# A change to a kernel

A Trainium2 kernel in raw Bass. Each change is traced through the code before it is run; then its result is given, and at the end why.

## The inputs

From the reference program:

~~~python
kernel_name = 'mk_gnn_preln_d1_gnn_r32_934935'
_drawn_inputs = setup_inputs
def setup_inputs(seed: int=0):
    np.random.seed(seed)
    _w = jnp.asarray
    def _rec_inputs():
        import jax
        import jax.numpy as jnp
        _gk = jax.random.key(seed)
        x = -0.0003713 + 1 * jax.random.normal(jax.random.fold_in(_gk, 1), (3125, 128), jnp.float32)
        _s = jax.random.randint(jax.random.fold_in(_gk, 2), (50000,), 0, 3125, jnp.int32)
        _d = jax.random.randint(jax.random.fold_in(_gk, 3), (50000,), 0, 3125, jnp.int32)
        _loop = jnp.arange(3125, dtype=jnp.int32)
        src = jnp.concatenate([_s, _d, _loop])
        dst = jnp.concatenate([_d, _s, _loop])
        _o = jnp.argsort(dst, stable=True)
        src = src[_o]
        dst = dst[_o]
        return (x, src, dst)
    x, src, dst = _rec_inputs()
    def _L0_gnn_setup():
        import jax, jax.numpy as jnp
        import numpy as np
        N_NODES = 3125
        N_EDGES = 18750
        H = 128
        NUM_STEPS = 5
        key = jax.random.key(seed)
        ks = jax.random.split(key, 8)
        s = 0.05
        return {'x': jax.random.normal(ks[0], (N_NODES, H), dtype=jnp.float32), 'edge_index': jax.random.randint(ks[1], (2, N_EDGES), 0, N_NODES, dtype=jnp.int64), 'W_msg': jax.random.normal(ks[2], (H, H), dtype=jnp.float32) * s, 'b_msg': jax.random.normal(ks[3], (H,), dtype=jnp.float32) * s, 'W_ih': jax.random.normal(ks[4], (3 * H, H), dtype=jnp.float32) * s, 'W_hh': jax.random.normal(ks[5], (3 * H, H), dtype=jnp.float32) * s, 'b_ih': jax.random.normal(ks[6], (3 * H,), dtype=jnp.float32) * s, 'b_hh': jax.random.normal(ks[7], (3 * H,), dtype=jnp.float32) * s}
    _L0_gnn_all = _L0_gnn_setup()
    _L0_gnn_in = {k: v for k, v in _L0_gnn_all.items() if k in ('W_msg', 'b_msg', 'W_ih', 'W_hh', 'b_ih', 'b_hh')}
    del _L0_gnn_all
    return {'x': x, 'src': src, 'dst': dst, 'L0_gnn_W_msg': _L0_gnn_in['W_msg'], 'L0_gnn_b_msg': _L0_gnn_in['b_msg'], 'L0_gnn_W_ih': _L0_gnn_in['W_ih'], 'L0_gnn_W_hh': _L0_gnn_in['W_hh'], 'L0_gnn_b_ih': _L0_gnn_in['b_ih'], 'L0_gnn_b_hh': _L0_gnn_in['b_hh']}
def setup_inputs(seed=0):
    import zlib
    import numpy as np
    out = dict(_drawn_inputs(seed))
    spreads = {}
    factors = {}
    for name, (base, spread) in spreads.items():
        noise = np.random.default_rng([zlib.crc32(name.encode()), seed]).standard_normal(out[name].shape)
        drawn = base * np.exp(spread * noise) if base else spread * noise
        out[name] = jnp.asarray(drawn.astype(out[name].dtype))
    for name, factor in factors.items():
        out[name] = (out[name] * factor).astype(out[name].dtype)
    return out
~~~

## The kernel

This version passes the check below. Parts that the changes do not touch are left out, as marked.

~~~python
import concourse.bass as bass
from concourse import mybir
from contextlib import ExitStack
def gnn_gated_recurrent_kernel(nc, x, src, dst, W_msg, b_msg, W_ih, W_hh, b_ih, b_hh, out):
    f32, f16, i32 = mybir.dt.float32, mybir.dt.float16, mybir.dt.int32
    ALU, ACT, AX = mybir.AluOpType, mybir.ActivationFunctionType, mybir.AxisListType
    N, H = x.shape
    E = src.shape[0]
    STEPS = 5
    P = 128
    NCH = (N + P - 1) // P
    LASTP = N - (NCH - 1) * P
    TW = 512
    NT = (N + TW - 1) // TW
    TQ = TW // P
    RS = N + 1
    WIDTH = [min(TW, N - TW * j) for j in range(NT)]
    CHUNKS = [[(k, min(P, N - P * k)) for k in range(TQ * j, min(TQ * j + TQ, NCH))] for j in range(NT)]
    BLK = 5
    NB = N // BLK
    RH = 25
    RL = N // RH
    SW, LW = 128, RL + 1
    CAP = 256
    NS = CAP // P
    BG = 125
    NG = NB // BG
    SEG = 256
    NSMP = E // SEG
    BATCH = 4
    GRP = 25
    NGRP = NB // GRP
    SIZES = [BATCH] * (GRP // BATCH) + [GRP % BATCH]
    BPG = len(SIZES)
    SLOT = [b % 4 for b in range(BPG)]
    PRIOR = [3, 3, 3, 7, 4, 4, 4]
    HI_AFTER = [2 * j + 1 for j in range(NT)]
    assert TQ == 4 and HI_AFTER[-1] < 2 * BPG and 4 * BPG >= NCH
    LATE = 3
    LAG = LATE + 1
    EARLY = 4
    DIV_MUL, DIV_SHIFT = 4195, 19
    assert N == NB * BLK == RH * RL and NB == NG * BG and BLK * RH == 125
    assert all((r * DIV_MUL) >> DIV_SHIFT == r // RL for r in range(N)) and N * DIV_MUL < 2 ** 24
    ET = E // 125
    UN = 3
    assert NGRP % 2 == 1 and (NCH - LATE) % 2 == 0
    assert ET * 125 == E and ET % UN == 0 and STEPS % 2 == 1
    adj_dram = nc.dram_tensor("adj_scratch", [N, N], f16).ap()
    counts_dram = adj_dram.rearrange("(b c) (h l) -> (c h) b l", c=BLK, l=RL)
    msg_dram = nc.dram_tensor("msg_scratch", [N, H], f32).ap()
    with ExitStack() as ctx:
        def sb(name, shape, dt):
            return ctx.enter_context(nc.sbuf_tensor(name, shape, dt))
        def sem(name):
            return ctx.enter_context(nc.semaphore(name))
# ... lines 57 to 75 left out
        flag = sb("flag", [1, 1], i32)
# ... lines 77 to 81 left out
        def carve(n, dt=f32):
            a = early[:, take[0]:take[0] + n]
            take[0] += n
            return a if dt is f32 else a.bitcast(dt)
# ... lines 86 to 112 left out
        OHN = BATCH * NS
# ... lines 114 to 126 left out
        ps = ctx.enter_context(nc.psum_tensor("ps", [P, 8, TW], f32))
        psAgg = [ps[:, 0, :], ps[:, 1, :]]
        psR, psZ, psI, psH, psM = (ps[:, i, :] for i in range(2, 7))
        psX = ps[:, 7, :]
# ... lines 131 to 166 left out
        flag_ready = sem("flag_ready")
        onehots_ready = sem("onehots_ready")
        blocks_done = sem("blocks_done")
        counts_staged = sem("counts_staged")
        stage_written = [sem("stage_written_even"), sem("stage_written_odd")]
        adj_loaded = sem("adj_loaded")
        late_loaded = [sem(f"late_loaded{i}") for i in range(LATE)]
# ... lines 174 to 185 left out
        z_times = sem("z_times")
        h_ready = sem("h_ready")
        msg_done = sem("msg_done")
        msg_hi = sem("msg_hi")
# ... lines 190 to 208 left out
        def past(n):
            return n + 1
        def mpart(par, k, part):
            return par * (NCH * 2 * H) + (k * 2 + part) * H
        @block.sync
        def _(sp):
# ... lines 215 to 227 left out
            def write_counts(g, par):
                sp.wait_ge(counts_staged, BPG * (g + 1))
                sp.sem_inc(sp_turn, 1)
                slot = stage[:, par * GRP * RL:(par + 1) * GRP * RL].rearrange("p (b j) -> p b j", j=RL)
                to = counts_dram[:, bass.ds(g * GRP, GRP), :]
                sp.dma_start(to[0:120], slot[0:120]).then_inc(stage_written[par], 16)
                sp.dma_start(to[120:125], slot[120:125]).then_inc(stage_written[par], 16)
            write_counts(0, 0)
            with sp.Fori(1, NGRP - 1, 2) as g:
                write_counts(g, 1)
                write_counts(g + 1, 0)
            sp.wait_ge(flag_ready, 1)
            fast = sp.value_load(flag[0:1, 0:1], min_val=0, max_val=1)
            with sp.If(fast):
                sp.wait_ge(msgs_moved, STEPS - 1)
                xres = msgs[:, mpart(1, 0, 0):].bitcast(f32).rearrange("p (k f) -> p k f", f=H)
                sp.dma_start(xres[:, 0:NCH - 1, :], x[0:(NCH - 1) * P, :].rearrange("(k p) f -> p k f", p=P)
                             ).then_inc(x_again, 16)
                sp.dma_start(xres[0:LASTP, NCH - 1, :], x[(NCH - 1) * P:N, :]).then_inc(x_again, 16)
                for j in range(NT):
                    sp.wait_ge(out_added, j + 1)
                    k0, n = CHUNKS[j][0][0], len(CHUNKS[j])
                    if WIDTH[j] == TW:
                        sp.dma_start(out[TW * j:TW * (j + 1), :].rearrange("(k p) f -> p k f", p=P),
                                     xres[:, k0:k0 + n, :]).then_inc(out_written, 16)
                    else:
                        sp.dma_start(out[TW * j:N, :], xres[0:LASTP, k0, :]).then_inc(out_written, 16)
                sp.wait_ge(out_written, 16 * NT)
            with sp.Else():
                sp.wait_ge(chunk_summed, NCH - LATE)
                sp.dma_start(g_dst[0:125, :], dst.rearrange("(p t) -> p t", t=ET)).then_inc(g_edges, 16)
                sp.dma_start(g_srci[0:125, :], src.rearrange("(p t) -> p t", t=ET)).then_inc(g_edges, 16)
                node = g_node.rearrange("p (k f) -> p k f", f=H)
                with sp.Fori(0, STEPS) as s:
                    sp.wait_ge(g_node_ready, past(NT * (s + 1)))
                    sp.sem_inc(sp_turn, 1)
                    sp.dma_start(msg_dram[0:(NCH - 1) * P, :].rearrange("(k p) f -> p k f", p=P),
                                 node[:, 0:NCH - 1, :]).then_inc(g_node_written, 16)
                    sp.dma_start(msg_dram[(NCH - 1) * P:N, :], node[0:LASTP, NCH - 1, :]).then_inc(g_node_written, 16)
                sp.wait_ge(agg_done, past(STEPS * NT))
                sp.wait_ge(h_ready, past(STEPS * NT))
                sp.dma_start(node[:, 0:NCH - 1, :], x[0:(NCH - 1) * P, :].rearrange("(k p) f -> p k f", p=P)
                             ).then_inc(x_again, 16)
                sp.dma_start(node[0:LASTP, NCH - 1, :], x[(NCH - 1) * P:N, :]).then_inc(x_again, 16)
                sp.wait_ge(out_added, NT)
                sp.dma_start(out[0:(NCH - 1) * P, :].rearrange("(k p) f -> p k f", p=P),
                             node[:, 0:NCH - 1, :]).then_inc(out_written, 16)
                sp.dma_start(out[(NCH - 1) * P:N, :], node[0:LASTP, NCH - 1, :]).then_inc(out_written, 16)
                sp.wait_ge(out_written, 32)
        @block.gpsimd
        def _(pool):
            pool.iota(blk_i[0:BG, :], pattern=[[BLK * BG, NG]], base=0, channel_multiplier=BLK).then_inc(consts, 1)
            pool.memset(ident[:, :], 0.0).then_inc(consts, 1)
            pool.memset(ones[:, :], 1.0).then_inc(consts, 1)
            pool.memset(ones2[:, :], 1.0).then_inc(consts, 1)
            pool.wait_ge(consts, 4)
            pool.affine_select(out=ident[:, :], in_=ident[:, :], compare_op=ALU.not_equal, fill=1.0, base=0,
                               pattern=[[-1, P]], channel_multiplier=1).then_inc(consts, 1)
# ... lines 286 to 288 left out
            def gather(to, g, offsets, of, done):
                pool.indirect_dma_start(out=to[0:BG, g, :], out_offset=None, in_=flat[of],
                                        in_offset=bass.IndirectOffsetOnAxis(ap=offsets[0:BG, g:g + 1], axis=1)
                                        ).then_inc(done, 16)
# ... lines 293 to 299 left out
            def groups_written(k, par):
                pool.wait_ge(stage_written[0], 16 * k + 32 + 16 * par)
                pool.wait_ge(stage_written[1], 16 * k + 32 - 16 * par)
            def load_chunk(k, par, rows, first=False):
                groups_written(k, par)
                if not first:
                    pool.wait_ge(adj_loaded, 16 * k)
                pool.dma_start(adj[0:rows, bass.ds(k * RS, N)], adj_dram[bass.ds(k * P, rows), :]
                               ).then_inc(adj_loaded, 16)
# ... lines 309 to 314 left out
            load_chunk(NCH - LATE - 1, 1, P)
            pool.wait_ge(flag_ready, 1)
            fast = pool.value_load(flag[0:1, 0:1], min_val=0, max_val=1)
            with pool.If(fast):
                pool.wait_ge(last_cleared, 1)
                for k in range(NCH - LATE, NCH):
                    rows = min(P, N - k * P)
                    groups_written(min(k, NGRP - 2), min(k, NGRP - 2) % 2)
                    pool.dma_start(adj[0:rows, k * RS:k * RS + N], adj_dram[k * P:k * P + rows, :]
                                   ).then_inc(late_loaded[k - NCH], 16)
            with pool.Else():
# ... lines 326 to 329 left out
                with pool.Fori(0, STEPS) as s:
                    pool.wait_ge(g_node_written, 32 * (s + 1))
                    pool.sem_inc(pool_turn, 1)
                    with pool.Fori(0, ET // UN) as u:
                        for i in range(UN):
                            pool.wait_ge(g_index, s * ET + u * UN + (i + 1))
                            pool.sem_inc(pool_turn, 1)
                            pool.indirect_dma_start(
                                out=g_msg[0:125, :], out_offset=None, in_=msg_dram,
                                in_offset=bass.IndirectOffsetOnAxis(ap=g_idx[0:125, :], axis=0)
                            ).then_inc(g_gathered[i], 16)
        @block.vector
        def _(v):
            for started in (n_arg, h_ready, g_node_ready):
                v.sem_inc(started, 1)
            chain = [0]
            def link(ins):
                chain[0] += 1
                ins.then_inc(dv, 1)
                v.wait_ge(dv, chain[0])
# ... lines 350 to 370 left out
            v.wait_ge(dv, chain[0])
            nc.vector.tensor_scalar(lnve, bnmv[:, :, 1], 1e-5, None, ALU.add).then_inc(ln_var, 1)
            v.wait_ge(seg_loaded, 16 * NG)
            link(nc.vector.tensor_copy(seg_f[0:BG], seg_i[0:BG]))
# ... lines 375 to 377 left out
            link(nc.vector.tensor_tensor(start_f[0:BG, :], off_f[0:BG, :], cnt_b[0:BG, :], ALU.add))
            nc.vector.tensor_scalar(start_i[0:BG, :], start_f[0:BG, :], float(E - CAP), None, ALU.min
                                    ).then_inc(fine_off, 1)
            v.wait_ge(ln_sd, 1)
# ... lines 382 to 386 left out
            link(nc.vector.tensor_reduce(bnd[:, 0:1], wnat[:, 0, :], AX.X, ALU.add, apply_absolute_value=True))
            link(nc.vector.tensor_scalar(bcol[:, 7:8].bitcast(i32), bcol[:, 6:7].bitcast(i32), 0x7FFFFFFF, None,
                                         ALU.bitwise_and))
            link(nc.vector.tensor_scalar(bnd[:, 1:2], bnd[:, 0:1], 12.0, 1e-30, ALU.mult, ALU.add))
            link(nc.vector.tensor_tensor(bnd[:, 0:1], bnd[:, 1:2], bcol[:, 7:8], ALU.add))
            link(nc.vector.tensor_scalar(bndi[:, 1:2], bndi[:, 0:1], 0x7F800000, None, ALU.bitwise_and))
            link(nc.vector.tensor_scalar(bndi[:, 2:3], bndi[:, 1:2], 0x7F800000, None, ALU.bitwise_xor))
            link(nc.vector.tensor_scalar(bnd[:, 2:3], bnd[:, 2:3], float(2 ** 13), None, ALU.mult))
            nc.vector.tensor_scalar(wnat[:, 0, :], wnat[:, 0, :], bnd[:, 2:3], None, ALU.mult).then_inc(wm_scaled, 1)
            link(nc.vector.tensor_scalar(bnd[:, 3:4], bnd[:, 1:2], float(2 ** -14), None, ALU.mult))
            link(nc.vector.tensor_tensor(brz[:, :], bcol[:, 0:2], bcol[:, 3:5], ALU.add))
            link(nc.vector.tensor_scalar(bcol[:, 7:8], bcol[:, 6:7], bnd[:, 2:3], None, ALU.mult))
            link(nc.vector.tensor_copy(bhi16[:, :], bcol[:, 7:8]))
            link(nc.vector.tensor_copy(bhl[:, 0:1], bhi16[:, :]))
            nc.vector.tensor_tensor(bhl[:, 1:2], bcol[:, 7:8], bhi16[:, :], ALU.subtract).then_inc(b_split, 1)
            nc.vector.memset(msgs[:, mpart(0, NCH - 1, 0):mpart(0, NCH - 1, 2)], 0.0).then_inc(dv_msg_pad, 1)
            def lo_part(m, par, j, bank=6):
                v.wait_ge(msg_hi, m + 1)
                rows, n, k0 = CHUNKS[j][-1][1], len(CHUNKS[j]), CHUNKS[j][0][0]
                tile = msgs[0:rows, mpart(par, k0, 0):mpart(par, k0 + n, 0)].rearrange("p (k a f) -> p k a f", a=2, f=H)
                nc.vector.tensor_tensor(tile[:, :, 1, :], ps[0:rows, bank, 0:n * H].rearrange("p (k f) -> p k f", f=H),
                                        tile[:, :, 0, :], ALU.subtract).then_inc(msg_lo, 1)
            def edge_keys(g):
                v.wait_ge(win_loaded[g], 32)
                nc.vector.tensor_scalar(rm_i[0:BG, g], src_i[0:BG, g], float(DIV_MUL), None, ALU.mult).then_inc(dv, 1)
                nc.vector.tensor_scalar(cl_f[0:BG, g], dst_i[0:BG, g], blk_f[0:BG, g:g + 1], None, ALU.subtract
                                        ).then_inc(dv, 1)
                chain[0] += 2
                v.wait_ge(dv, chain[0])
                link(nc.vector.tensor_scalar(rh_i[0:BG, g], rm_i[0:BG, g], DIV_SHIFT, None, ALU.logical_shift_right))
                link(nc.vector.scalar_tensor_tensor(out=sk_f[0:BG, g], in0=cl_f[0:BG, g], scalar=float(RH),
                                                    in1=rh_i[0:BG, g], op0=ALU.mult, op1=ALU.add))
                link(nc.vector.tensor_scalar(sc_f[0:BG, g], sk_f[0:BG, g], -1.0, 255.0, ALU.max, ALU.min))
                nc.vector.scalar_tensor_tensor(out=lk_f[0:BG, g], in0=rh_i[0:BG, g], scalar=float(-RL),
                                               in1=src_i[0:BG, g], op0=ALU.mult, op1=ALU.add).then_inc(keys_ready, 1)
                nc.vector.tensor_scalar(seg_f[0:BG, g], cl_f[0:BG, g], float(BLK), None, ALU.is_lt, op1=ALU.add,
                                        accum_out=nlow[0:BG, g:g + 1]).then_inc(dv, 1)
                nc.vector.tensor_scalar(junk[0:BG, 0:CAP], cl_f[0:BG, g], 0.0, None, ALU.is_lt, op1=ALU.add,
                                        accum_out=nhigh[0:BG, g:g + 1]).then_inc(dv, 1)
                chain[0] += 2
            def copy_skey(g):
                v.wait_ge(keyT_ready, g + 1)
                nc.vector.tensor_copy(
                    skey.rearrange("p (b s d) -> p b s d", s=NS, d=2)[:, BG * g:BG * (g + 1)],
                    ps[:, 4, 0:NS * P].rearrange("p (s b d) -> p b s d", s=NS, d=1)[:, 0:BG]
                    .broadcast_to([P, BG, NS, 2])).then_inc(skey_copied, 1)
# ... lines 433 to 437 left out
            v.wait_ge(dv, chain[0])
            link(nc.vector.tensor_tensor(ndiff[:, :], nlow[:, :], nhigh[:, :], ALU.subtract))
            nc.vector.tensor_reduce(nval[:, 0:1], ndiff[:, :], AX.X, ALU.add).then_inc(nval_ready, 1)
            def onehots(b, kcol, prior):
                if prior is not None:
                    v.wait_ge(blocks_done, prior)
                n = SIZES[b] * NS
                for oh, key, w in ((ohS, skey, SW), (ohL, lkey, LW)):
                    k4 = key[:, bass.ds(kcol, n * 2)].rearrange("p (t o d) -> p t o d", o=1, d=2)
                    i4 = iota[:, 0:w].rearrange("p (o j d) -> p o j d", o=1, d=2)
                    shape = [P, n, w // 2, 2]
                    nc.vector.tensor_tensor(oh[SLOT[b]][:, 0:n].rearrange("p t (j d) -> p t j d", d=2),
                                            k4.broadcast_to(shape), i4.broadcast_to(shape), ALU.is_equal
                                            ).then_inc(onehots_ready, 1)
            v.wait_ge(lkey_copied, NG)
            def lo_after(i):
                if i - 2 in HI_AFTER:
                    j = HI_AFTER.index(i - 2)
                    lo_part(j, 0, j, init_bank[j])
            for b in range(BPG):
                onehots(b, b * OHN * 2, b - 3 if b >= 4 else None)
                lo_after(b)
            for b in range(BPG):
                onehots(b, GRP * NS * 2 + b * OHN * 2, BPG + b - PRIOR[b] + 1)
                lo_after(BPG + b)
            lo_after(2 * BPG + 1)
            v.wait_ge(nval_summed, 1)
            nc.vector.tensor_scalar(flag[0:1, 0:1], psX[0:1, 0:1], float(E), None, ALU.is_equal).then_inc(flag_ready, 1)
            with v.Fori(2, NGRP) as g:
                for b in range(BPG):
                    onehots(b, g * (GRP * NS * 2) + b * OHN * 2, g * BPG + (b - PRIOR[b] + 1))
            v.wait_ge(flag_ready, 1)
            fast = v.value_load(flag[0:1, 0:1], min_val=0, max_val=1)
            def gates(g, cols, w):
                v.wait_ge(r_ready, past(g + 1))
                v.wait_ge(n_summed, g + 1)
                v.wait_ge(n_ready, past(g))
                nc.vector.scalar_tensor_tensor(out=tS[:, 0:w], in0=psH[:, 0:w], scalar=bcol[:, 5:6], in1=rS[:, 0:w],
                                               op0=ALU.add, op1=ALU.mult).then_inc(gated, 1)
                v.wait_ge(gated, g + 1)
                nc.vector.tensor_tensor(tS[:, 0:w], psI[:, 0:w], tS[:, 0:w], ALU.add).then_inc(n_arg, 1)
                v.wait_ge(n_ready, past(g + 1))
                h = hT[:, cols:cols + w]
                nc.vector.tensor_tensor(rS[:, 0:w], h, nS[:, 0:w], ALU.subtract).then_inc(h_minus_n, 1)
                v.wait_ge(h_minus_n, g + 1)
                v.wait_ge(z_ready, past(g + 1))
                nc.vector.tensor_tensor(rS[:, 0:w], rS[:, 0:w], zS[:, 0:w], ALU.mult).then_inc(z_times, 1)
                v.wait_ge(z_times, g + 1)
                nc.vector.tensor_tensor(h, rS[:, 0:w], nS[:, 0:w], ALU.add).then_inc(h_ready, 1)
            with v.If(fast):
                v.wait_ge(blocks_done, NGRP * BPG)
                nc.vector.memset(adj[:, (NCH - 1) * RS:NCH * RS], 0.0).then_inc(last_cleared, 1)
                v.wait_ge(stage_written[0], 32 * (NGRP // 2 + 1))
                v.wait_ge(stage_written[1], 32 * (NGRP // 2))
                def move_messages(s):
                    v.wait_ge(agg_done, past(NT * (s + 1)))
                    v.wait_ge(msg_lo, NT * (s + 1) + EARLY)
                    nc.vector.tensor_copy(msgs[:, mpart(0, 0, 0):mpart(0, TQ * EARLY, 0)],
                                          msgs[:, mpart(1, 0, 0):mpart(1, TQ * EARLY, 0)]).then_inc(msgs_moved, 1)
                def first_step():
                    for j in range(EARLY):
                        gates(j, TW * j, TW)
                    lo_part(NT, 1, 0)
                    lo_part(NT + 1, 1, 1)
                    gates(EARLY, TW * EARLY, TW)
                    lo_part(NT + 2, 1, 2)
                    gates(EARLY + 1, TW * (EARLY + 1), TW)
                    lo_part(NT + 3, 1, 3)
                    move_messages(0)
                    lo_part(NT + 4, 0, 4)
                    gates(NT - 1, TW * (NT - 1), WIDTH[NT - 1])
                def step(s, last):
                    g0 = s * NT
                    lo_part(g0 + NT - 2, 0, NT - 2)
                    lo_part(g0 + NT - 1, 0, NT - 1)
                    for j in range(NT):
                        gates(g0 + j, TW * j, WIDTH[j])
                        if last:
                            if j >= 1:
                                add_x(j - 1)
                        elif 1 <= j <= EARLY:
                            lo_part(g0 + NT + j - 1, 1, j - 1)
                            if j == EARLY:
                                move_messages(s)
                        elif j == NT - 2:
                            lo_part(g0 + NT + j - 1, 0, j - 1)
                    if last:
                        add_x(NT - 1)
                xres = msgs[:, mpart(1, 0, 0):].bitcast(f32).rearrange("p (k f) -> p k f", f=H)
                def add_x(j):
                    v.wait_ge(outT_done, j + 1)
                    if j == 0:
                        v.wait_ge(x_again, 32)
                    rows, n, k0 = CHUNKS[j][-1][1], len(CHUNKS[j]), CHUNKS[j][0][0]
                    nc.vector.tensor_tensor(xres[0:rows, k0:k0 + n, :],
                                            psM[0:rows, 0:n * H].rearrange("p (k f) -> p k f", f=H),
                                            xres[0:rows, k0:k0 + n, :], ALU.add).then_inc(out_added, 1)
# ... lines 535 to 538 left out
            with v.Else():
# ... lines 540 to 544 left out
                with v.Fori(0, STEPS) as s:
# ... lines 546 to 552 left out
                    with v.Fori(0, ET) as t:
                        v.wait_ge(g_tile_done, past(s * ET + t))
                        nc.vector.tensor_copy(g_idx[0:125, :], g_dst[0:125, bass.ds(t, 1)]).then_inc(g_index, 1)
                        nc.vector.tensor_scalar(g_one[0:125, :], g_iota[0:125, :], g_src[0:125, bass.ds(t, 1)], None,
                                                ALU.is_equal).then_inc(g_onehot, 1)
                    v.wait_ge(agg_done, past(NT * (s + 1)))
                    for j in range(NT):
                        nc.vector.tensor_scalar(g_agg[:, TW * j:TW * j + WIDTH[j]], ps[:, j, 0:WIDTH[j]], invs, None,
                                                ALU.mult).then_inc(g_copied, 1)
                    for j in range(NT):
                        gates(s * NT + j, TW * j, WIDTH[j])
                v.wait_ge(x_again, 32)
                for j in range(NT):
# ... lines 566 to 571 left out
        def _(act):
# ... lines 573 to 586 left out
            nc.scalar.activation(bm2[:, :], ps[0:2, 1, 3 * P:4 * P], ACT.Copy).then_inc(wT_copied, 1)
            def hi_part(m, par, j, bank=6):
                act.wait_ge(msg_done, m + 1)
                rows, n, k0 = CHUNKS[j][-1][1], len(CHUNKS[j]), CHUNKS[j][0][0]
                tile = msgs[0:rows, mpart(par, k0, 0):mpart(par, k0 + n, 0)].rearrange("p (k a f) -> p k a f", a=2, f=H)
                nc.scalar.activation(tile[:, :, 0, :], ps[0:rows, bank, 0:n * H].rearrange("p (k f) -> p k f", f=H),
                                     ACT.Copy).then_inc(msg_hi, 1)
            def copy_lkey(g):
                act.wait_ge(keyT_ready, g + 1)
                nc.scalar.activation(
                    lkey.rearrange("p (b s d) -> p b s d", s=NS, d=2)[:, BG * g:BG * (g + 1)],
                    ps[:, 5, 0:NS * P].rearrange("p (s b d) -> p b s d", s=NS, d=1)[:, 0:BG]
                    .broadcast_to([P, BG, NS, 2]), ACT.Copy).then_inc(lkey_copied, 1)
            copy_lkey(0)
            copy_lkey(1)
            for j in range(NT):
                act.wait_ge(xT_ready, j + 1)
                nc.scalar.activation(hT[:, TW * j:TW * j + WIDTH[j]], ps[:, 2 + j % 2, 0:WIDTH[j]], ACT.Copy
                                     ).then_inc(h0_ready, 1)
            for g in range(2, NG):
                copy_lkey(g)
            act.wait_ge(dv_msg_pad, 1)
            def stage_batch(b, par, ready, free=None):
                act.wait_ge(blocks_done, ready)
                if b == 0 and free is not None:
                    act.wait_ge(stage_written[par], free)
                col = (par * GRP + b * BATCH) * RL
                nc.scalar.activation(stage[0:125, col:col + SIZES[b] * RL].rearrange("p (b j) -> p b j", j=RL),
                                     blkps[SLOT[b]][0:125, 0:SIZES[b], 0:RL], ACT.Copy).then_inc(counts_staged, 1)
            for g in range(2):
                for b in range(BPG):
                    stage_batch(b, g, g * BPG + b + 1)
                    if g * BPG + b in HI_AFTER:
                        j = HI_AFTER.index(g * BPG + b)
                        hi_part(j, 0, j, init_bank[j])
            for b in range(BPG):
                stage_batch(b, 0, 2 * BPG + b + 1, 32)
            with act.Fori(3, NGRP - 1, 2) as g:
                for b in range(BPG):
                    stage_batch(b, 1, g * BPG + b + 1, 16 * (g - 1))
                for b in range(BPG):
                    stage_batch(b, 0, g * BPG + BPG + b + 1, 16 * (g + 1))
            act.wait_ge(flag_ready, 1)
            fast = act.value_load(flag[0:1, 0:1], min_val=0, max_val=1)
            def gates(g, w):
                act.wait_ge(r_summed, g + 1)
                act.wait_ge(h_ready, past(g))
                nc.scalar.activation(rS[:, 0:w], psR[:, 0:w], ACT.Sigmoid, bias=brz[:, 0:1]).then_inc(r_ready, 1)
                act.wait_ge(z_summed, past(g + 1))
                nc.scalar.activation(zS[:, 0:w], psZ[:, 0:w], ACT.Sigmoid, bias=brz[:, 1:2]).then_inc(z_ready, 1)
                act.wait_ge(n_arg, past(g + 1))
                nc.scalar.activation(nS[:, 0:w], tS[:, 0:w], ACT.Tanh, bias=bcol[:, 2:3]).then_inc(n_ready, 1)
            with act.If(fast):
                def evac(g, w, bank):
                    act.wait_ge(agg_done, past(g + 1))
                    act.wait_ge(z_summed, past(g))
                    nc.scalar.activation(aggT[:, 0:w], bank[:, 0:w], ACT.Identity, scale=invs
                                         ).then_inc(aggT_ready, 1)
                act.wait_ge(stage_written[0], 32 * (NGRP // 2 + 1))
                act.wait_ge(stage_written[1], 32 * (NGRP // 2))
                def first_step():
                    for j in range(EARLY):
                        evac(j, TW, acc0[j])
                        gates(j, TW)
                    evac(EARLY, TW, psAgg[0])
                    hi_part(NT, 1, 0)
                    hi_part(NT + 1, 1, 1)
                    gates(EARLY, TW)
                    evac(EARLY + 1, TW, psAgg[1])
                    hi_part(NT + 2, 1, 2)
                    gates(EARLY + 1, TW)
                    evac(NT - 1, WIDTH[NT - 1], psAgg[0])
                    hi_part(NT + 3, 1, 3)
                    hi_part(NT + 4, 0, 4)
                    gates(NT - 1, WIDTH[NT - 1])
                def step(s, last):
                    g0 = s * NT
                    hi_part(g0 + NT - 2, 0, NT - 2)
                    hi_part(g0 + NT - 1, 0, NT - 1)
                    evac(g0, TW, psAgg[0])
                    for j in range(NT):
                        if j < NT - 1:
                            evac(g0 + j + 1, WIDTH[j + 1], psAgg[(j + 1) % 2])
                        gates(g0 + j, WIDTH[j])
                        if not last and 1 <= j < NT - 1:
                            hi_part(g0 + NT + j - 1, 1 if j <= EARLY else 0, j - 1)
                first_step()
                with act.Fori(1, STEPS - 1) as s:
                    step(s, False)
                step(STEPS - 1, True)
            with act.Else():
                with act.Fori(0, STEPS) as s:
                    for j in range(NT):
                        gates(s * NT + j, WIDTH[j])
        @block.tensor
        def _(pe):
            for started in (z_summed, agg_done, g_tile_done):
                pe.sem_inc(started, 1)
            pe.wait_ge(smp_conv, 1)
            pe.wait_ge(consts, 6)
            nc.tensor.matmul(psX[0:BG, 0:NSMP], ones[0:1, 0:BG], smp_f[0:1, :], start=True, stop=True
                             ).then_inc(smp_spread, 1)
            pe.wait_ge(wm_scaled, 1)
# ... lines 690 to 694 left out
            def node_product(chunks, bank=6):
                for k, rows in chunks:
                    to = ps[0:rows, bank, (k % TQ) * H:(k % TQ + 1) * H]
                    nc.tensor.matmul(to, hT[:, P * k:P * k + rows], WmT[:, :], start=True, stop=False)
                    last = nc.tensor.matmul(to, ones2[0:2, 0:rows], bm2[0:2, :], start=False, stop=True)
                return last
            def edge_key_transposes(g):
                pe.wait_ge(keys_ready, g + 1)
                if g >= 1:
                    pe.wait_ge(skey_copied, g)
                    pe.wait_ge(lkey_copied, g)
                for bank, key in ((4, sc_f), (5, lk_f)):
                    for t in range(NS):
                        last = nc.tensor.transpose(ps[:, bank, t * P:t * P + BG], key[0:BG, g, t * P:(t + 1) * P],
                                                   ident[0:BG, 0:BG])
                last.then_inc(keyT_ready, 1)
            edge_key_transposes(0)
            edge_key_transposes(1)
            for j in range(NT):
# ... lines 714 to 716 left out
                for k, rows in CHUNKS[j]:
                    last = nc.tensor.transpose(ps[:, 2 + j % 2, (k % TQ) * P:(k % TQ) * P + rows], xs[0:rows, k, :],
                                               ident[0:rows, 0:rows])
                last.then_inc(xT_ready, 1)
            for g in range(2, NG):
                edge_key_transposes(g)
            pe.wait_ge(nval_ready, 1)
            nc.tensor.matmul(psX[0:1, 0:1], nval[0:BG, 0:1], onecol[0:BG, 0:1], start=True, stop=True
                             ).then_inc(nval_summed, 1)
            pe.wait_ge(wT_copied, 4)
# ... lines 727 to 729 left out
            def count_blocks(b, ready, free):
                pe.wait_ge(onehots_ready, ready)
                if free is not None:
                    pe.wait_ge(counts_staged, free)
                for i in range(SIZES[b]):
                    for t in range(NS):
                        last = nc.tensor.matmul(blkps[SLOT[b]][:, i, 0:RL], ohS[SLOT[b]][:, i * NS + t, :],
                                                ohL[SLOT[b]][:, i * NS + t, 0:RL], start=(t == 0), stop=(t == NS - 1),
                                                skip_group_check=True)
                last.then_inc(blocks_done, 1)
            def count_group(g, beside=lambda b: None):
                for b in range(BPG):
                    if isinstance(g, int) and g == 0:
                        count_blocks(b, 2 * (b + 1), b - 3 if b >= 4 else None)
                    else:
                        count_blocks(b, g * (2 * BPG) + 2 * (b + 1), g * BPG + (b - PRIOR[b] + 1))
                    beside(b)
            def first_messages(g):
                def beside(b):
                    i = g * BPG + b
                    j = i // 2
                    if i % 2 == 0 and j >= 3:
                        pe.wait_ge(msg_lo, j - 2)
                    two = [c for c in CHUNKS[j] if c[0] in (2 * i, 2 * i + 1)]
                    if two:
                        last = node_product(two, init_bank[j])
                        if two[-1] == CHUNKS[j][-1]:
                            last.then_inc(msg_done, 1)
                return beside
            EARLY_SUMS = [(part, j) for part in range(2) for j in range(EARLY)]
            def sum_chunk(k, which, start=False):
                for part, j in which:
                    last = nc.tensor.matmul(acc0[j], msgs[:, bass.ds(mpart(0, k, part), H)],
                                            adj[:, bass.ds(k * RS + TW * j, TW)], start=start and part == 0,
                                            stop=False, skip_group_check=True)
                if which[-1] == EARLY_SUMS[-1]:
                    last.then_inc(chunk_summed, 1)
            def early_sums(k, start=False):
                def beside(b):
                    if b == 0:
                        pe.wait_ge(adj_loaded, 16 * k + 16)
                    sum_chunk(k, EARLY_SUMS[b:b + 1] if b < BPG - 1 else EARLY_SUMS[b:], start)
                return beside
            count_group(0, first_messages(0))
            count_group(1, first_messages(1))
            with pe.Fori(2, LAG) as g:
                count_group(g)
            pe.wait_ge(flag_ready, 1)
            pe.wait_ge(msg_lo, NT)
            count_group(LAG, early_sums(0, start=True))
            with pe.Fori(LAG + 1, NGRP) as g:
                count_group(g, early_sums(g - LAG))
            for k in range(NGRP - LAG, NCH - LATE):
                pe.wait_ge(adj_loaded, 16 * (k + 1))
                sum_chunk(k, EARLY_SUMS)
            fast = pe.value_load(flag[0:1, 0:1], min_val=0, max_val=1)
            def gru_products(g, j, src_agg):
                w = WIDTH[j]
                h = hT[:, TW * j:TW * j + w]
                pe.wait_ge(r_ready, past(g))
                nc.tensor.matmul(psR[:, 0:w], WhhT[:, 0, :], h, start=True, stop=False)
                nc.tensor.matmul(psR[:, 0:w], WihT[:, 0, :], src_agg, start=False, stop=True).then_inc(r_summed, 1)
                pe.wait_ge(n_arg, past(g))
                nc.tensor.matmul(psH[:, 0:w], WhhT[:, 2, :], h, start=True, stop=True)
                nc.tensor.matmul(psI[:, 0:w], WihT[:, 2, :], src_agg, start=True, stop=True).then_inc(n_summed, 1)
                pe.wait_ge(z_ready, past(g))
                nc.tensor.matmul(psZ[:, 0:w], WhhT[:, 1, :], h, start=True, stop=False)
                nc.tensor.matmul(psZ[:, 0:w], WihT[:, 1, :], src_agg, start=False, stop=True).then_inc(z_summed, 1)
            def out_transpose(j):
                for k, rows in CHUNKS[j]:
                    last = nc.tensor.transpose(psM[0:rows, (k % TQ) * H:(k % TQ + 1) * H], hT[:, P * k:P * k + rows],
                                               ident[:, :])
                last.then_inc(outT_done, 1)
            with pe.If(fast):
                def messages(m, j):
                    pe.wait_ge(msg_hi, m)
                    pe.wait_ge(msg_lo, m)
                    node_product(CHUNKS[j]).then_inc(msg_done, 1)
                def aggregate(j, k0, k1, waits={}):
                    w = WIDTH[j]
                    for k in range(k0, k1):
                        if k in waits:
                            pe.wait_ge(msg_lo, waits[k])
                        for part in range(2):
                            last = nc.tensor.matmul(psAgg[j % 2][:, 0:w], msgs[:, mpart(0, k, part):mpart(0, k, part) + H],
                                                    adj[:, k * RS + TW * j:k * RS + TW * j + w],
                                                    start=(k == 0 and part == 0), stop=(k == NCH - 1 and part == 1))
                    if k1 == NCH:
                        last.then_inc(agg_done, 1)
                def gru(g, j):
                    pe.wait_ge(aggT_ready, past(g + 1))
                    gru_products(g, j, aggT[:, 0:WIDTH[j]])
                def first_step():
                    for j in range(EARLY):
                        for k in range(NCH - LATE, NCH):
                            if j == 0:
                                pe.wait_ge(late_loaded[k - NCH], 16)
                            for part in range(2):
                                last = nc.tensor.matmul(acc0[j], msgs[:, mpart(0, k, part):mpart(0, k, part) + H],
                                                        adj[:, k * RS + TW * j:k * RS + TW * (j + 1)], start=False,
                                                        stop=(k == NCH - 1 and part == 1), skip_group_check=True)
                        last.then_inc(agg_done, 1)
                    gru(0, 0)
                    aggregate(EARLY, 0, NCH)
                    gru(1, 1)
                    aggregate(EARLY + 1, 0, NCH)
                    gru(2, 2)
                    gru(3, 3)
                    pe.wait_ge(aggT_ready, past(EARLY + 1))
                    aggregate(NT - 1, 0, NCH)
                    pe.wait_ge(h_ready, past(2))
                    messages(NT, 0)
                    messages(NT + 1, 1)
                    gru(4, 4)
                    pe.wait_ge(h_ready, past(3))
                    messages(NT + 2, 2)
                    gru(5, 5)
                    pe.wait_ge(h_ready, past(5))
                    messages(NT + 3, 3)
                    messages(NT + 4, 4)
                    gru(6, 6)
                def step(s, last):
                    g0 = s * NT
                    K0 = TQ * (NT - 2)
                    pe.wait_ge(aggT_ready, past(g0))
                    pe.wait_ge(msgs_moved, s)
                    aggregate(0, 0, K0, {TQ * EARLY: g0 + EARLY + 1})
                    pe.wait_ge(h_ready, past(g0))
                    messages(g0 + NT - 2, NT - 2)
                    messages(g0 + NT - 1, NT - 1)
                    aggregate(0, K0, NCH, {K0: g0 + NT - 1, K0 + TQ: g0 + NT})
                    for j in range(NT):
                        if j < NT - 1:
                            if j >= 1:
                                pe.wait_ge(aggT_ready, past(g0 + j))
                            aggregate(j + 1, 0, NCH)
                        gru(g0 + j, j)
                        if 1 <= j < NT - 1:
                            pe.wait_ge(h_ready, past(g0 + j))
                            if last:
                                if j >= 2:
                                    pe.wait_ge(out_added, j - 1)
                                out_transpose(j - 1)
                            else:
                                messages(g0 + NT + j - 1, j - 1)
                first_step()
                with pe.Fori(1, STEPS - 1) as s:
                    step(s, False)
                step(STEPS - 1, True)
                for j in range(NT - 2, NT):
                    pe.wait_ge(h_ready, past(NT * (STEPS - 1) + j + 1))
                    pe.wait_ge(out_added, j)
                    out_transpose(j)
            with pe.Else():
                with pe.Fori(0, STEPS) as s:
                    pe.wait_ge(h_ready, past(s * NT))
                    for j in range(NT):
                        pe.wait_ge(g_node_ready, past(s * NT + j))
                        node_product(CHUNKS[j]).then_inc(g_node_sum, 1)
                    pe.wait_ge(g_node_ready, past(s * NT + NT))
                    def edges(u, i, first=False, final=False):
                        pe.wait_ge(g_gathered[i], s * (16 * ET // UN) + 16 * u + 16)
                        pe.wait_ge(g_onehot, s * ET + u * UN + (i + 1))
                        for j in range(NT):
                            last = nc.tensor.matmul(ps[:, j, 0:WIDTH[j]], g_msg[0:125, :],
                                                    g_one[0:125, TW * j:TW * j + WIDTH[j]], start=first, stop=final,
                                                    skip_group_check=True)
                            if final:
                                last.then_inc(agg_done, 1)
                        if not final:
                            last.then_inc(g_tile_done, 1)
                    for i in range(UN):
                        edges(0, i, first=(i == 0))
# ... lines 903 to 909 left out
                    for j in range(NT):
                        gru_products(s * NT + j, j, g_agg[:, TW * j:TW * j + WIDTH[j]])
                pe.wait_ge(h_ready, past(STEPS * NT))
                for j in range(NT):
                    if j >= 1:
                        pe.wait_ge(out_added, j)
                    out_transpose(j)
_INS = ['x', 'src', 'dst', 'L0_gnn_W_msg', 'L0_gnn_b_msg', 'L0_gnn_W_ih', 'L0_gnn_W_hh', 'L0_gnn_b_ih', 'L0_gnn_b_hh']
_OUTS = [((3125, 128), 'float32')]
def kernel(**inputs):
# ... lines 920 to 925 left out
    for name in _INS:
        a = _np.ascontiguousarray(inputs[name])
        arrays[f"in_{name}_dram"] = a
        args.append(nc.dram_tensor(f"in_{name}_dram", a.shape, _mybir.dt.from_np(a.dtype), kind="ExternalInput").ap())
    for i, (shape, dtype) in enumerate(_OUTS):
        dt = _mybir.dt.from_np(_np.dtype(dtype))
        args.append(nc.dram_tensor(f"out_{i}_dram", shape, dt, kind="ExternalOutput").ap())
# ... lines 933 to 937 left out
~~~

## The check

Each version is built for the chip and then run in the instruction-level simulator with its race detector on. The run must end, and the outputs must be finite and agree with the reference within bounds. A version can fail by a data race, a semaphore race, a deadlock, NaN or inf, wrong values, a read of memory that it has not written, or a refusal by the build. The simulator fills memory that was never written with NaN and refuses most reads of bytes that still belong to an earlier tile. The race detector takes semaphore waits and drains, with what follows from them, as order. Queue order serves between TensorE's matmuls and transposes, except in the row-tile case below; on another engine it does not order a compute instruction's write after an earlier compute instruction's read, whatever the distance. It also counts as data races, when nothing orders them, two engines on one PSUM bank and 32-partition quadrant, reads included; two matmuls from different row tiles of one tiling mode into one bank and quadrant; and two Pool instructions in which different Q7 cores both read or both write the same 16 partitions, the cores being counted from each operand's start partition. A wait on an engine's compute instruction covers its earlier compute instructions. Most reads of SBUF or PSUM bytes last written under another tensor's name are refused, padding included.

## Change 1, to the kernel above

~~~diff
--- before.py
+++ after.py
@@ -462,7 +462,7 @@
                 lo_after(BPG + b)
             lo_after(2 * BPG + 1)
             v.wait_ge(nval_summed, 1)
-            nc.vector.tensor_scalar(flag[0:1, 0:1], psX[0:1, 0:1], float(E), None, ALU.is_equal).then_inc(flag_ready, 1)
+            nc.vector.tensor_scalar(flag[0:1, 0:1], psX[0:1, 0:1], float(E + 1), None, ALU.is_equal).then_inc(flag_ready, 1)
             with v.Fori(2, NGRP) as g:
                 for b in range(BPG):
                     onehots(b, g * (GRP * NS * 2) + b * OHN * 2, g * BPG + (b - PRIOR[b] + 1))
~~~

### Trace

1. One hunk, in the vector block: the immediate compared with `psX[0:1, 0:1]` (bank 7) goes from `float(E)` to `float(E + 1)`. It touches `flag[0:1, 0:1]` and `flag_ready`; the increment is unchanged. No shape, bank or tag moves.

2. What value does `flag` take? E = 2·50000 + 3125 = 103125, so the immediate is 103126, exact in fp32. `psX` holds the sum of `nlow - nhigh`, the edges found inside their windows. With 103125 edges and disjoint blocks of five nodes, 103126 is not reachable. The old flag was 1 when every edge was found; the new one is 0. It is still written, so `value_load(... max_val=1)` is in bounds.

3. Do all engines agree on the branch? SP, Pool, PE, ACT and DVE each wait `flag_ready` ≥ 1 and load the same word, so all five take `Else`. No engine waits on a semaphore raised only in `If`: `late_loaded`, `last_cleared` and `msgs_moved` are waited on only inside `If`.

4. Does `Else` start? SP waits `chunk_summed` ≥ NCH - LATE = 25 - 3 = 22. PE does k = 0 at group 4, k = 1..20 at groups 5..24, and k = 21 after the loop: 22 increments. Pool's last common load is chunk 21, after `stage_written` ≥ 384 and ≥ 352; the finals are 13·32 = 416 and 12·32 = 384. The wait closes.

5. Does `node_product` in bank 6 collide with ACT still staging groups 23 and 24? The `blkps` and `acc0` definitions are left out. Printed use of `acc0` beside `psAgg` and the GRU banks suggests 0, 1, 6, 7 for the sums and 2 to 5 for counts, but that is inference. For the edge matmuls in banks 0..6 the order is printed: they wait `g_gathered`, Pool waits `g_node_written`, and SP issues that only after `counts_staged` ≥ 7·25 = 175. ACT's last read is therefore behind them.

6. The early sums leave groups unstopped in `acc0`. Are stale partials added? Node products begin with `start=True`, and the first edge tile uses `first=(i == 0)`. The Trainium skill's PSUM page says `first_mm` clears the written-bits of the bank over the touched quadrants, and the output is overwritten. Stale sums do not enter.

7. Edge loop, ET = 825, UN = 3. Trip s=0, t=0: DVE waits `g_tile_done` ≥ 1, met by PE's initial increment; it writes `g_idx` and `g_one`; Pool waits `g_index` ≥ 1 and gathers; PE waits `g_gathered[0]` ≥ 16 and `g_onehot` ≥ 1. Tile t=1 needs `g_tile_done` ≥ 2, raised by tile 0. So rewriting `g_idx`, `g_one` and `g_msg` follows the earlier gather and matmul. Middle trip t=412 (u=137, i=1): `g_gathered[1]` ≥ 2208, which is 138·16. Last: u=274 gives 4400, equal to 16·825/3 per step.

8. Step 1, t=0 needs `g_tile_done` ≥ 826. The printed function raises it for each non-final tile only, 824, plus the initial 1 makes 825. Is one missing? The end of the edge loop is left out, so a separate increment may stand there; the printed text neither shows nor excludes it, and no deadlock can be charged to the diff from it.

9. `agg_done` rises NT = 7 per step, matching `past(NT * (s + 1))`. DVE copies banks 0..6 to `g_agg`; PE's wait on `g_copied` before the GRU products is left out. Next-step edge writes follow `h_ready` ≥ past(s·NT), which stands after the gates' reads of banks 2..5.

10. Values: the fallback gathers with `g_dst` and places by `g_src`. The input has both (s,d) and (d,s) for each edge, plus loops, so the adjacency is symmetric and the sum is the same.

11. Ending: SP waits `agg_done` and `h_ready` ≥ 36, reloads `x` into `node`, raises `x_again` to 32; the earlier `node` stores are behind `g_node_written`. PE gates each transpose after the first with `out_added` ≥ j; SP waits 7, then stores.

12. Weighing: the change forces the general path, which computes the same function with its own complete handshakes as far as printed. The riskiest access is the reuse of `g_idx`/`g_msg`, closed by `v.wait_ge(g_tile_done, past(s * ET + t))`. Residual risk lies in the unprinted aliases, the last-tile increment and the run length of 4125 edge tiles. The forecast is a pass.

Verdict before the run: it passes the check (chance of passing: 77 in 100).

### Result

The version failed with a semaphore race.

~~~text
SemaphoreRace: The program ends on core 0 but no engine of the core is ordered after these semaphore increments. Wait for each on core 0 before the program ends (a plain Pool drain also waits for Pool's own DMAs):
  semaphore $140 stage_written_even: SP (I-101) (incremented it to 400), SP (I-106) (incremented it to 416)
  semaphore $141 stage_written_odd: SP (I-83) (incremented it to 368), SP (I-88) (incremented it to 384)
~~~

## Trying a fix

The message names the last two increments of each stage semaphore. `write_counts` adds 32 per group: 13 even groups raise `stage_written[0]` to 416, 12 odd groups raise `stage_written[1]` to 384. Pool's last common wait, for chunk 21, reaches only 384 and 352, so 400/416 and 368/384 stay uncounted. The printed waits for the full totals in DVE and ACT stand inside `If(fast)`, and Pool's late chunks do too. The immediate `float(E + 1)` sends every engine into `Else`, where no wait covers groups 24 and 23. The repair must wait for both totals on that path. SP is the place: it issued these stores, and a wait at the head of its `Else` also puts them before the fallback's loads. The forced branch stays.

~~~diff
--- before.py
+++ after.py
@@ -255,4 +255,6 @@
                 sp.wait_ge(out_written, 16 * NT)
             with sp.Else():
+                sp.wait_ge(stage_written[0], 32 * (NGRP // 2 + 1))
+                sp.wait_ge(stage_written[1], 32 * (NGRP // 2))
                 sp.wait_ge(chunk_summed, NCH - LATE)
                 sp.dma_start(g_dst[0:125, :], dst.rearrange("(p t) -> p t", t=ET)).then_inc(g_edges, 16)
~~~

The thresholds evaluate to 416 and 384, the exact totals, so SP is ordered after all four named increments. No deadlock follows: SP has already issued every store, and none of them depends on `Else`. The waits add order and no increments. The remaining risk is a fault in the fallback that the end-of-program report hid, such as wrong values. The report came at the program's end and named only these semaphores, which speaks for a pass. Chance of passing: 91 in 100.

The patched version passed the check.

The run confirms that waits for 416 and 384 in SP's `Else` end the report and that the fallback's values meet the bounds; it does not show that the head of the branch is needed, and the patched version was not run on a chip. The patch cures the fault and keeps the forced branch. By the rule in the message, the same waits at the end of SP's `Else` would also serve; that version was not run.

## Why change 1 failed

The deciding rule comes from the message: some engine of the core must be ordered after each DMA's semaphore increment before the program ends. Before the change, the full-total waits on the fast path gave that order, and DVE, ACT and Pool each had them. The general path lacked that order before the change too: the diff edits only the immediate, and so makes the run take that path. Lines of `Else` are left out of the print, but the message shows that none of them supplies the order. Completion of the copies by itself is not such an order.

A chip would likely be unharmed (not run): the DMA page of the Trainium skill says a semaphore increment lands after all earlier writes of its SDMA engine, and SP's later 128-partition output DMA should use all 16 engines before `sp.wait_ge(out_written, 32)`. No printed `Else` line reads the last groups.

The trace in hindsight. Step 4 stopped short. It set the waited counts beside the final ones and concluded "The wait closes". It tested only whether the wait could be met, not whether anything waited for the remaining 32 on each semaphore.

Step 3 looked in one direction: semaphores raised only in `If`. The reverse, waits standing only in `If` for increments raised before the branch, was not examined, though `act.wait_ge(stage_written[0], 32 * (NGRP // 2 + 1))` is printed there.

Step 11 followed the output handshakes to the end without listing the DMA semaphores still open, and step 12's "complete handshakes" is therefore false. Comparing the highest wait printed on the `Else` path for each semaphore with its final count would have shown the gap.

Step 8's doubt about `g_tile_done` did not materialise: the message speaks of the program ending, so no hang occurred, and the patched version passed. That pass also bears out step 10's conclusion for the values.

To carry over. When a change sends a run down another branch, check for every DMA semaphore raised before the branch or on the path now taken that some engine is ordered after its last increments before the program ends. For a DMA semaphore, compare its final count with the largest wait on that path; a plain Pool drain also serves for Pool's own DMAs. A wait that lives only in the abandoned branch orders nothing in that run.
